# A change to a kernel

A Trainium2 kernel in raw Bass. Each change is traced through the code before it is run; then its result is given, and at the end why.

## The inputs

The reference program's inputs, by name, type and shape:

~~~text
x: float32 [3125, 128]
src: int32 [103125]
dst: int32 [103125]
edge_attr_32: float32 [103125, 32]
edge_attr_64: float32 [103125, 64]
edge_weight: float32 [103125]
L0_gnn_weight: float32 [128, 128]
L0_gnn_bias: float32 [128]
L1_gnn_rad_w0: float32 [64, 256]
L1_gnn_rad_b0: float32 [256]
L1_gnn_rad_w1: float32 [256, 128]
L1_gnn_rad_b1: float32 [128]
L1_gnn_sph_w0: float32 [32, 256]
L1_gnn_sph_b0: float32 [256]
L1_gnn_sph_w1: float32 [256, 128]
L1_gnn_sph_b1: float32 [128]
L1_gnn_wq: float32 [128, 128]
L1_gnn_wk: float32 [128, 128]
L1_gnn_wv: float32 [128, 128]
~~~

## The kernel

This version passes the check below. Parts that the changes do not touch are left out, as marked.

~~~python
from contextlib import ExitStack
import concourse.bass as bass
from concourse import mybir
P = 128
WIN = 42
PARTS = 3
DIGITS = 64
TILES = 4
GE = P * TILES
HEADS, HD = 8, 16
RAD, SPH, HID = 64, 32, 256
EPS = 1e-5
# ... lines 13 to 69 left out
def run_steps(eng, total, step, p=0, unroll=UNROLL, last=LAST):
    turns = (total - FIRST - last) // unroll
    assert FIRST + turns * unroll + last == total and turns > 0
    for c in range(FIRST):
        step(Step(c, p=p, total=total))
    with eng.Fori(0, turns) as i:
        for j in range(unroll):
            step(Step(FIRST + j, unroll, i, p, total))
    for c in range(total - last, total):
        step(Step(c, p=p, total=total))
# ... lines 80 to 83 left out
def build(nc, x, x_pad, src_idx, src_e, dst_e, dst_row, dst_first, cut_e, rad_t, sph_t, w_l0, b_l0, rad_w0, rad_b0,
# ... lines 85 to 102 left out
    assert (DEG_STEPS - FIRST - LAST) % UNROLL == 0
    CHUNKS = -(-NB // CHUNK)
    XS_DVE = 0, NB * 3 // 10, NB * 6 // 10
    XS_ACT = NB * 6 // 10, NB * 8 // 10, NB
    HI = NP // DIGITS
    with ExitStack() as ctx:
# ... lines 109 to 167 left out
        w0_raw = sb("w0_raw", [P, 2, HID])
        w0_hi = sb("w0_hi", [P, 2, HID], F32R)
        w0_lo = sb("w0_lo", [P, 2, HID], F32R)
# ... lines 171 to 238 left out
        s_whi = sem("s_whi")
# ... lines 240 to 242 left out
        s_pre = sem("s_pre")
        s_set = sem("s_set")
# ... lines 245 to 324 left out
        def passes(eng, sweep):
            return eng.value_load(passes_i[0:1, sweep - 1:sweep], min_val=1, max_val=(WINDOWS1, WINDOWS2)[sweep - 1])
        def steps1(eng, step, p):
            run_steps(eng, UNITS, step, p, UNROLL1, LAST1)
        def steps2(eng, step, p):
            run_steps(eng, UNITS, step, p, UNROLL2, LAST2)
# ... lines 331 to 337 left out
        def _(sp):
# ... lines 339 to 345 left out
            sp.wait_ge(s_pre, PRE.passes)
            n_pass1, n_pass2 = passes(sp, 1), passes(sp, 2)
            def load_features(m, mlp, group):
# ... lines 349 to 352 left out
                for j in range(2):
                    sp.dma_start(xraw[j * SPH:(j + 1) * SPH, k, 1, :], sph_t[:, ds(edge, GE)]).then_inc(mlp.s_x[k], 16)
# ... lines 355 to 376 left out
            with sp.Fori(0, n_pass1) as p:
# ... lines 378 to 385 left out
            def load_rows(pair):
                a, h = pair.slot(2), slice(2 * pair.slot(2), 2 * pair.slot(2) + 2)
# ... lines 388 to 418 left out
            for c in range(CHUNKS):
                n, rows = len(blocks(c)), slice(blocks(c)[0] * P, (blocks(c)[-1] + 1) * P)
# ... lines 421 to 423 left out
            for c in range(CHUNKS):
                n, rows = len(blocks(c)), slice(blocks(c)[0] * P, (blocks(c)[-1] + 1) * P)
# ... lines 426 to 456 left out
            with sp.Fori(0, n_pass2) as p:
# ... lines 458 to 461 left out
                sp.sem_inc(s_sp_pass, 1)
                first_loads(p + 1)
            for c in range(CHUNKS):
                sp.wait_ge(s_fnorm, blocks(c)[-1] + 1)
                full = [b for b in blocks(c) if (b + 1) * P <= N]
                if full:
                    sp.dma_start(out[full[0] * P:(full[-1] + 1) * P, :].rearrange("(b p) f -> p b f", p=P),
                                 nodes[:, full[0]:full[-1] + 1, :]).then_inc(s_out, 16)
            if N % P:
                sp.dma_start(out[N // P * P:N, :], nodes[0:N % P, N // P, :]).then_inc(s_out, 16)
            sp.wait_ge(s_out, 16 * (-(-(N // P) // CHUNK) + (1 if N % P else 0)))
        @block.gpsimd
        def _(pool):
            pool.iota(check[:, 0:KEYS], [[1, KEYS]], base=0, channel_multiplier=0,
                      allow_small_or_imprecise_dtypes=True).then_inc(s_const, 1)
            pool.wait_ge(s_const, 1)
            pool.tensor_copy(iota_key[:, :], check[:, 0:KEYS]).then_inc(s_const, 1)
            pool.memset(dig[:, :, COLS:DEG_STEPS * DEG_COLS, :], 255.0).then_inc(s_const, 1)
            pool.iota(iota_win[:, :], [[1, WIN]], base=0, channel_multiplier=0,
                      allow_small_or_imprecise_dtypes=True).then_inc(s_const, 1)
            pool.iota(iota_row[:, :, :], [[PARTS, WIN], [0, PARTS]], base=0, channel_multiplier=0,
                      allow_small_or_imprecise_dtypes=True).then_inc(s_const, 1)
            pool.memset(ones[:, :], 1.0).then_inc(s_const, 1)
            pool.memset(ident[:, :], 0.0).then_inc(s_const, 1)
            pool.wait_ge(s_const, 7)
            pool.affine_select(out=ident[:, :], in_=ident[:, :], compare_op=ALU.not_equal, fill=1.0, base=0,
                               pattern=[[-1, P]], channel_multiplier=1).then_inc(s_const, 1)
            pool.memset(acc[:, :], 0.0).then_inc(s_fill, 1)
            pool.memset(count[:, :], 0.0).then_inc(s_fill, 1)
            done = [0]
            def step(ins):
                done[0] += 1
                ins.then_inc(s_set, 1)
                return done[0]
            def step_wait(v):
                pool.wait_ge(s_set, v)
            pool.wait_ge(s_cast, CAST.dst)
            v = step(pool.tensor_tensor(rel[:, :].rearrange("p (g t) -> p g t", t=2 * TILES),
                                        dst_f[:, :].rearrange("p (g t) -> p g t", t=2 * TILES),
                                        base_f[:, :].unsqueeze(2).to_broadcast([P, PAIRS, 2 * TILES]), ALU.subtract))
            pool.wait_ge(s_cast, CAST.tile)
            step(pool.tensor_tensor(near[:, :], dst_f[:, COLS1:COLS], tile_f[:, :], ALU.subtract))
            whole = (DENSE - LEN1) // LEN
            rest = LEN1 + whole * LEN
            def spans(t):
                return t[:, LEN1:rest].rearrange("p (k t) -> p k t", t=LEN)
            step(pool.tensor_tensor(coff[:, 0:LEN1], tile_f[:, 0:LEN1], tile_f[:, 0:1].to_broadcast([P, LEN1]),
                                    ALU.subtract))
            step(pool.tensor_tensor(spans(coff), spans(tile_f), spans(tile_f)[:, :, 0:1].to_broadcast([P, whole, LEN]),
                                    ALU.subtract))
            v = step(pool.tensor_tensor(coff[:, rest:DENSE], tile_f[:, rest:DENSE],
                                        tile_f[:, rest:rest + 1].to_broadcast([P, DENSE - rest]), ALU.subtract))
            assert 2 + whole == SPANS
            step_wait(v)
            step(pool.tensor_copy(check[:, 0:COLS], rel[:, :]))
            step(pool.tensor_scalar(check[:, COLS:COLS + DENSE], near[:, :], (WIN - 0.4) / NARROW, None, ALU.mult))
            v = step(pool.tensor_scalar(check[:, COLS + DENSE:COLS + 2 * DENSE], coff[:, :],
                                        (WIN - 0.4) / (WIDE - NARROW + 1), None, ALU.mult))
            assert v == SET.rel, v
# ... lines 521 to 529 stand in the diff
                pool.sem_inc(s_go, 1)
                for t in range(TILES):
                    pool.indirect_dma_start(gath[:, k, t * width:(t + 1) * width], None, table,
                                            bass.IndirectOffsetOnAxis(ap=idx[:, pair.slot(4), j * TILES + t:j * TILES + t + 1], axis=0)
                                            ).then_inc(s_gath[k], 16)
            def sweep1(s):
                pool.wait_ge(s_idx1[s.slot(4)], s.round(4) * 16 + 16)
                for j in range(2):
                    if not s.before(2):
                        pool.wait_ge(s_sum1, (s - 2).tick + 1)
                    gather(s, j, s_idx1, s_gath1, gath1, xs_d, D)
            def sweep2(s):
                for pair in pairs2(s):
                    pool.wait_ge(s_idx2[pair.slot(4)], pair.round(4) * 16 + 16)
                    for j in range(2):
                        group = pair.sub(2, j, G)
                        if not group.before(RING2):
                            pool.wait_ge(s_msg, (group - RING2).tick + 1)
                        gather(pair, j, s_idx2, s_gath2, gath2, kv_d, 2 * D)
            def start_over(s_gath, groups, s_again):
                k = len(s_gath)
                pool.sem_inc(s_go, 1)
                pool.inc_swdge_sem(s_gath, [16 * TILES * ((groups + k - 1 - j) // k) for j in range(k)], mode="sub")
                pool.sem_inc(s_again, 1)
            with pool.Fori(0, n_pass1) as p:
                steps1(pool, sweep1, p)
                pool.wait_ge(s_acc1, p * UNITS + UNITS)
                start_over(s_gath1, 2 * UNITS, s_again[0])
            for c in range(CHUNKS):
# ... lines 559 to 564 stand in the diff
                pool.wait_ge(s_kvt[j], 16 * chunks_in(j, 4))
            with pool.Fori(0, n_pass2) as p:
                steps2(pool, sweep2, p)
                pool.wait_ge(s_acc2, p * PAIRS + PAIRS)
                start_over(s_gath2, G, s_again[1])
        @block.scalar
        def _(act):
            for j in range(2):
                act.dma_start(w0_raw[j * RAD:(j + 1) * RAD, 0, :], rad_w0).then_inc(s_wts, 16)
            for j in range(4):
                act.dma_start(w0_raw[j * SPH:(j + 1) * SPH, 1, :], sph_w0).then_inc(s_wts, 16)
            for j, b in enumerate((rad_b1, sph_b1)):
                act.dma_start(b1_rows[j:j + 1, :], b.rearrange("(o f) -> o f", o=1)).then_inc(s_wts, 16)
            for j, b in enumerate((rad_b0, sph_b0)):
                act.dma_start(b0[:, 2 * j:2 * j + 2], b.rearrange("(c p) -> p c", p=P),
                              allow_slow_non_contiguous=True).then_inc(s_wts, 16)
            for j, w in enumerate((rad_w1, sph_w1)):
                act.dma_start(w1[:, 2 * j:2 * j + 2, :], w.rearrange("(c p) f -> p c f", p=P)).then_inc(s_wts, 16)
            act.dma_start(w_l0_sb[:, :], w_l0).then_inc(s_wts, 16)
            act.dma_start(b_l0_sb[:, :], b_l0.partition_broadcast(P)).then_inc(s_wts, 16)
            for j, w in enumerate((wq, wk, wv)):
                act.dma_start(wqkv[:, j * D:(j + 1) * D], w).then_inc(s_wts, 16)
            act.dma_start(nodes[:, :, :], x_pad).then_inc(s_wts, 16)
            act.dma_start(cut[:, :], cut_e).then_inc(s_wts, 16)
            act.wait_ge(s_dst, 32)
            act.activation(base_f[:, :], base_bi[:, :], ACT.Copy).then_inc(s_cast, 1)
            act.activation(dst_f[:, :], dst_ei[:, :], ACT.Copy).then_inc(s_cast, 1)
            act.wait_ge(s_tile, 32)
            act.activation(tile_f[:, :], tile_i[:, :], ACT.Copy).then_inc(s_cast, 1)
            act.activation(relrow0[:, :, :], dst_rowi[:, :, :], ACT.Copy).then_inc(s_cast, 1)
            act.wait_ge(s_wts, WEIGHTS)
            act.activation(w0_hi[:, :, :], w0_raw[:, :, :], ACT.Copy).then_inc(s_whi, 1)
            act.activation(wqkv[:, 0:D], wqkv[:, 0:D], ACT.Copy, scale=1.0 / (HD ** 0.5 * AVG_NEIGHBORS)).then_inc(s_whi, 1)
            act.wait_ge(s_pre, PRE.deg)
            act.activation(dinv[:, :], dinv[:, :], ACT.Sqrt).then_inc(s_degp, 1)
            act.wait_ge(s_pre, PRE.dinv)
            for b in range(XS_ACT[0], NB):
                act.activation(xs_sb[:, b, :], nodes[:, b, :], ACT.Copy, scale=dinv[:, b:b + 1]).then_inc(s_xsa, 1)
            xs_rows = xs_d.rearrange("(b p) f -> p b f", p=P)
            for j in range(2):
                act.wait_ge(s_pre, PRE.xs + j)
                act.dma_start(xs_rows[:, XS_DVE[j]:XS_DVE[j + 1], :],
                              xs_sb[:, XS_DVE[j]:XS_DVE[j + 1], :]).then_inc(s_xs, 16)
                act.wait_ge(s_xsa, XS_ACT[j + 1] - XS_ACT[0])
                act.dma_start(xs_rows[:, XS_ACT[j]:XS_ACT[j + 1], :],
                              xs_sb[:, XS_ACT[j]:XS_ACT[j + 1], :]).then_inc(s_xs, 16)
            act.activation(low_f[:, :], half_i[:, 0, :], ACT.Copy).then_inc(s_cast, 1)
# ... lines 612 to 618 stand in the diff
            def seed_bias(w_ps, mlp):
                act.activation(w_ps.rearrange("p (t f) -> p t f", t=TILES),
                               b1_full[:, :].unsqueeze(1).to_broadcast([P, TILES, D]), ACT.Copy).then_inc(mlp.s_seed, 1)
            def split_hi(s, mlp):
                k = s.slot(mlp.ring)
                act.wait_ge(mlp.s_x[k], (s.round(mlp.ring) + 1) * 48)
                if not s.before(2):
                    act.wait_ge(mlp.s_l1, ((s - 2).tick + 1) * 4)
                act.activation(xsplit[0:RAD, s.slot(2), :, :], xraw[:, k, :, :], ACT.Copy).then_inc(mlp.s_hi, 1)
            def silu(s, mlp):
                hid_ps = hid1_ps if mlp is mlp1 else hid2_ps
                for c in range(4):
                    act.wait_ge(mlp.s_l1, s.tick * 4 + c + 1)
                    if c == 0 and not s.before(2):
                        act.wait_ge(mlp.s_w, (s - 2).tick + 1)
                    act.activation(hid[:, s.slot(2), c, :], hid_ps[s.sub(4, c, 4 * s.total).slot(len(hid_ps))][:, :], ACT.Silu,
                                   bias=b0[:, c:c + 1]).then_inc(mlp.s_silu, 1)
            def activate(s, mlp):
                if s.before(1):
                    split_hi(s, mlp)
                    split_hi(s + 1, mlp)
                    silu(s, mlp)
                if not s.is_last(2):
                    split_hi(s + 2, mlp)
                if not s.is_last():
                    silu(s + 1, mlp)
            def sweep1(s):
                activate(s, mlp1)
                act.wait_ge(mlp1.s_w, s.tick + 1)
                if not s.before(2):
                    act.wait_ge(s_wstore[s.slot(2)], ((s - 2).round(2) + 1) * 16)
                act.activation(w_sb[:, s.slot(2), :], w1_ps[0][:, :], ACT.Copy).then_inc(s_wcopy, 1)
                if not s.is_last():
                    act.wait_ge(s_wcopy, s.tick + 1)
                    seed_bias(w1_ps[0][:, :], mlp1)
                if s.c % SPAN == SPAN - 1:
                    clear_counts(s.span(SPANS) - 1)
                if s.is_last():
                    clear_counts(s.span(SPANS))
            def clear_counts(k):
                act.wait_ge(s_span, k.tick + 1)
                own = counts[:, k.slot(2), :, :]
                act.activation(own, own, ACT.Copy, scale=0.0).then_inc(s_zero, 1)
            with act.Fori(0, n_pass1) as p:
                steps1(act, sweep1, p)
                for j in range(2):
                    act.wait_ge(s_wstore[j], (p + 1) * 16 * ((UNITS + 1 - j) // 2))
                act.wait_ge(s_acc1, p * UNITS + UNITS)
            def root(c, s_var, s_std):
                act.wait_ge(s_var, c + 1)
                r = rstd[:, blocks(c)[0]:blocks(c)[-1] + 1]
                act.activation(r, r, ACT.Sqrt).then_inc(s_std, 1)
            def scaled(c, s_shift, s_norm):
                act.wait_ge(s_shift, c + 1)
                for b in blocks(c):
                    act.activation(nodes[:, b, :], nodes[:, b, :], ACT.Identity, bias=shift[:, b:b + 1],
                                   scale=rstd[:, b:b + 1]).then_inc(s_norm, 1)
            def copy_transposes(c):
                act.wait_ge(s_tr, c + 1)
                cols = slice(0, len(blocks(c)) * P)
                own = slice(blocks(c)[0] * P, (blocks(c)[-1] + 1) * P)
                act.activation(x_t[:, own], bank[2 + c % 2][:, cols], ACT.Copy).then_inc(s_trc, 1)
            def q_hi(c):
                cols = slice(0, len(blocks(c)) * D)
                act.wait_ge(s_projq, c + 1)
                if c >= 4:
                    act.wait_ge(s_qt[c % 4], 48 * (c // 4) + (48 if c % 4 == 1 else 0))
                act.activation(q_parts[:, c % 4, 0, cols], bank[4 + c % 2][:, cols], ACT.Copy).then_inc(s_hi, 1)
            def q_mid(c):
                cols = slice(0, len(blocks(c)) * D)
                act.wait_ge(s_rest, c + 1)
                act.activation(q_parts[:, c % 4, 1, cols], q_rest[:, c % 2, cols], ACT.Copy).then_inc(s_mid, 1)
            def copy_kv(c):
                if c >= 4:
                    act.wait_ge(s_kvt[c % 4], c // 4 * 16)
                for b in blocks(c)[::2]:
                    n = min(2, NB - b)
                    act.wait_ge(s_proj, b + n)
                    act.activation(kv_out[:, c % 4, b % CHUNK:b % CHUNK + n, :].rearrange("p b f -> p (b f)"),
                                   bank[6 + b // 2 % 2][:, 0:n * 2 * D], ACT.Copy).then_inc(s_projc, 1)
            root(0, s_var, s_std)
            root(1, s_var, s_std)
            scaled(0, s_shift, s_norm)
            for c in range(CHUNKS + 1):
                if c < CHUNKS:
                    copy_transposes(c)
                if c + 1 < CHUNKS:
                    scaled(c + 1, s_shift, s_norm)
                if c >= 1:
                    copy_kv(c - 1)
                if c + 2 < CHUNKS:
                    root(c + 2, s_var, s_std)
            for c in range(CHUNKS + 1):
                if c < CHUNKS:
                    q_hi(c)
                if c >= 1:
                    q_mid(c - 1)
            def sweep2(s):
                first = s.sub(4, 0, G)
                for j, m in enumerate(mlps2(s)):
                    activate(m, mlp2)
                    if not m.before(1) and not m.is_last():
# ... lines 721 to 726 stand in the diff
            root(0, s_fvar, s_fstd)
            root(1, s_fvar, s_fstd)
            for c in range(CHUNKS):
                scaled(c, s_fshift, s_fnorm)
                if c + 2 < CHUNKS:
                    root(c + 2, s_fvar, s_fstd)
        @block.tensor
        def _(pe):
            b1_wide = b1_rows[:, :].unsqueeze(1).to_broadcast([2, TILES, D])
            def count_src(s):
                b = s.slot(4)
                pe.wait_ge(s_hot, s.n + 1)
                for t in range(DEG_COLS):
                    half = t % 2 * DIGITS
                    mm = pe.matmul(bank[1][half:half + DIGITS, 0:HI], lo_hot[:, b, t, :], hi_hot[:, b, t, :],
                                   start=(isinstance(s.n, int) and s.n == 0 and t < 2),
                                   stop=(isinstance(s.n, int) and s.n == DEG_STEPS - 1 and t >= DEG_COLS - 2),
                                   skip_group_check=True)
                mm.then_inc(s_degmm, 1)
            run_steps(pe, DEG_STEPS, count_src)
            pe.wait_ge(s_wts, WEIGHTS)
            pe.wait_ge(s_const, 8)
            pe.matmul(bank[4][:, :], ones[0:2, :], b1_wide, start=True, stop=True).then_inc(s_bias, 1)
            pe.wait_ge(s_pre, PRE.viol)
            pe.matmul(bank[0][:, 0:1], ones[:, :], small[:, 2:3], start=True, stop=True).then_inc(s_viol, 1)
# ... lines 752 to 758 stand in the diff
                k = len(hid_ps)
                if 0 in chunks:
                    pe.wait_ge(mlp.s_lo, s.tick + 1)
                for c in chunks:
                    if not s.before(1) or c >= k:
                        pe.wait_ge(mlp.s_silu, s.tick * 4 + c + 1 - k)
                    to = hid_ps[s.sub(4, c, 4 * s.total).slot(k)][:, :]
                    m, cols = c // 2, slice((c % 2) * P, (c % 2) * P + P)
                    mm = pe.matmul(to, w0_hi[:, m, cols], xsplit[:, b, m, :], start=True, stop=(m == 1))
                    if m == 0:
                        mm = pe.matmul(to, w0_lo[:, m, cols], xsplit[:, b, m, :], start=False, stop=True)
                    mm.then_inc(mlp.s_l1, 1)
            def layer2(s, mlp, w_ps, chunks=range(4)):
                b = s.slot(2)
                seeded = 1 if mlp is mlp1 else 2
                if 0 in chunks:
                    if s.before(seeded):
                        pe.matmul(w_ps[:, :], ones[0:2, :], b1_wide, start=True, stop=False, skip_group_check=True)
                    else:
                        earlier = Step(s.c - seeded, s.unroll, s.i, s.p, s.total - seeded)
                        pe.wait_ge(mlp.s_seed, earlier.tick + 1)
                for c in chunks:
                    pe.wait_ge(mlp.s_silu, s.tick * 4 + c + 1)
                    for t in range(TILES):
                        mm = pe.matmul(w_ps[:, t * D:(t + 1) * D], hid[:, b, c, t * P:(t + 1) * P], w1[:, c, :],
                                       start=False, stop=(c == 3), skip_group_check=True)
                if 3 in chunks:
                    mm.then_inc(mlp.s_w, 1)
            def add_tile(rows, b, k):
                first = k if k + 2 < 2 * TILES else k - 2
                at = 2 * WIN - (k - first) * WIN
                return pe.matmul(bank[7][:, at:at + 3 * WIN], rows,
                                 onehot[:, b, first:first + 3, :].rearrange("p t n -> p (t n)"), start=(k == 0),
                                 stop=(k == 2 * TILES - 1), skip_group_check=True)
            def sum1(s):
                b = s.slot(2)
                pe.wait_ge(s_hot1, s.tick + 1)
                if not s.before(1):
                    pe.wait_ge(s_acc1, s.tick)
                if s.c % SPAN == SPAN - 1:
                    pe.wait_ge(s_wide, (s.span(SPANS) - 1).tick + 1)
                if s.is_last():
                    pe.wait_ge(s_wide, s.span(SPANS).tick + 1)
                for j in range(2):
                    k = 2 * b + j
                    pe.wait_ge(s_gath1[k], (s.turn(2) + 1) * 16 * TILES)
                    for t in range(TILES):
                        mm = add_tile(gath1[:, k, t * D:(t + 1) * D], b, j * TILES + t)
                mm.then_inc(s_sum1, 1)
            def count_batch(s, j):
                batch = s.sub(BATCHES, j, BATCHES * (UNITS - 1))
                pe.wait_ge(s_batch, batch.tick + 1)
                if not batch.before(2):
                    pe.wait_ge(s_add, (batch - 2).tick * 2 + 2)
                for t in range(2):
                    mm = pe.matmul(count_ps[j % 2][:, t * KEYS:(t + 1) * KEYS], low_hot[:, 2 * j + t, :],
                                   key_hot[:, 2 * j + t, :], start=True, stop=True, skip_group_check=True)
                mm.then_inc(s_count, 1)
# ... lines 817 to 844 left out
            with pe.Fori(0, n_pass1) as p:
# ... lines 846 to 895 left out
            def expand_q(g):
# ... lines 897 to 902 left out
                for t in range(TILES):
                    to, edges = q_ps[j][:, t * D:(t + 1) * D], slice(t * P, (t + 1) * P)
# ... lines 905 to 948 left out
            with pe.Fori(0, n_pass2) as p:
# ... lines 950 to 956 left out
                    mm = pe.transpose(bank[c % 2][:, at:at + P], acc[:, b * P:(b + 1) * P], ident[:, :])
                mm.then_inc(s_ftr, 1)
        @block.vector
        def _(dve):
            done = [0]
            def pre(ins):
                done[0] += 1
                ins.then_inc(s_pre, 1)
                return done[0]
            def pre_wait(v):
                dve.wait_ge(s_pre, v)
            def pair_bcast(row):
                return row.unsqueeze(2).to_broadcast([P, PAIRS, 2 * TILES])
            def by_pair(t):
                return t.rearrange("p (g t) -> p g t", t=2 * TILES)
            dve.wait_ge(s_const, 3)
            dve.wait_ge(s_src, 16)
            pre(dve.tensor_scalar(dig_i[:, 0, :], src_i[:, :], DIGITS - 1, None, ALU.bitwise_and))
            v = pre(dve.tensor_scalar(dig_i[:, 1, :], src_i[:, :], DIGITS.bit_length() - 1, None, ALU.logical_shift_right))
            pre_wait(v)
            v = pre(dve.tensor_copy(dig[:, :, 0:COLS, :], dig_i[:, :, :].unsqueeze(3).to_broadcast([P, 2, COLS, 2])))
            pre_wait(v)
            def hots(s):
                b = s.slot(4)
                if not s.before(4):
                    dve.wait_ge(s_degmm, (s - 4).n + 1)
                for j, (hot, w) in enumerate(((lo_hot, DIGITS), (hi_hot, HI))):
                    shape = [P, DEG_COLS, w // 2, 2]
                    digits = dig[:, j, ds(s.n * DEG_COLS, DEG_COLS), :].unsqueeze(2).to_broadcast(shape)
                    values = iota_key[:, 0:w].rearrange("p (a k) -> p a k", k=2).unsqueeze(1).to_broadcast(shape)
                    last = dve.tensor_tensor(hot[:, b, :, :].rearrange("p t (a k) -> p t a k", k=2), digits, values,
                                             ALU.is_equal)
                last.then_inc(s_hot, 1)
            run_steps(dve, DEG_STEPS, hots)
            pre(dve.tensor_scalar(half_i[:, 0, :], src_i[:, COLS1:COLS], LO - 1, None, ALU.bitwise_and))
            v = pre(dve.tensor_scalar(half_i[:, 1, :], src_i[:, COLS1:COLS], LO.bit_length() - 1, None, ALU.logical_shift_right))
            assert v == PRE.half, v
            dve.wait_ge(s_degmm, DEG_STEPS)
            for own, half in ((deg, 0), (deg_odd, DIGITS)):
                by_half = bank[1][half:half + DIGITS, 0:HI].rearrange("p (b h) -> p h b", h=2)
                pre(dve.tensor_copy(own[0:DIGITS, :], by_half[:, 0, :]))
                v = pre(dve.tensor_copy(own[DIGITS:P, :], by_half[:, 1, :]))
            pre_wait(v)
            v = pre(dve.tensor_tensor(deg[:, :], deg[:, :], deg_odd[:, :], ALU.add))
            pre_wait(v)
            v = pre(dve.tensor_scalar(dinv[:, :], deg[:, :], 1.0, None, ALU.max))
            assert v == PRE.deg, v
            dve.wait_ge(s_degp, 1)
            v = pre(dve.reciprocal(dinv[:, :], dinv[:, :]))
            pre_wait(v)
            v = pre(dve.scalar_tensor_tensor(out=dinv[:, :], in0=deg[:, :], scalar=0.5, in1=dinv[:, :],
                                             op0=ALU.is_gt, op1=ALU.mult))
            assert v == PRE.dinv, v
            dve.wait_ge(s_wts, WEIGHTS)
            pre_wait(v)
            for j in range(2):
                own = slice(XS_DVE[j], XS_DVE[j + 1])
                v = pre(dve.tensor_tensor(xs_sb[:, own, :], nodes[:, own, :],
# ... lines 1015 to 1027 stand in the diff
            pre_wait(v)
            v = pre(dve.tensor_scalar(small[:, 0:1], small[:, 0:1], WIN - 0.5, None, ALU.is_gt))
            pre_wait(v)
            v = pre(dve.scalar_tensor_tensor(out=small[:, 2:3], in0=small[:, 1:2], scalar=-0.1, in1=small[:, 0:1],
                                             op0=ALU.is_lt, op1=ALU.add))
            assert v == PRE.viol, v
            dve.wait_ge(s_viol, 1)
            v = pre(dve.tensor_scalar(small[:, 3:4], bank[0][:, 0:1], 0.5, None, ALU.is_lt))
            pre_wait(v)
            pre(dve.tensor_scalar(passes_i[:, 0:1], small[0:1, 3:4], float(1 - WINDOWS1), float(WINDOWS1),
                                  ALU.mult, ALU.add))
# ... lines 1039 to 1045 stand in the diff
            pre(dve.tensor_scalar(span_f[:, :], span_f[:, :], small[0:1, 3:4], None, ALU.mult))
            pre(dve.tensor_scalar(coff_i[:, :], coff[0:1, :], small[0:1, 3:4], None, ALU.mult))
            pre(dve.tensor_scalar(small[:, 5:6], small[:, 3:4], float(WIN - NARROW), float(NARROW), ALU.mult, ALU.add))
            v_t = pre(dve.tensor_scalar(tile_f[:, :], tile_f[:, :], small[:, 3:4], None, ALU.mult))
            pre_wait(v)
            pre(dve.tensor_tensor(by_pair(rel0[:, :]), by_pair(dst_f[:, :]), pair_bcast(base_f[:, :]), ALU.subtract))
            pre_wait(v_rb)
            pre(dve.tensor_scalar(relrow0[:, :, :], relrow0[:, :, :], small[0:PAIRS, 4:5], None, ALU.subtract))
            pre_wait(v_t)
            pre(dve.tensor_tensor(near[:, :], dst_f[:, COLS1:COLS], tile_f[:, :], ALU.subtract))
            v = pre(dve.memset(off[:, :], 0.0))
            pre_wait(v)
            n_pass1 = passes(dve, 1)
            def start_pass1(p):
                own = slice(0, COLS1)
                dve.tensor_scalar(base_i[:, :], base_f[0:1, :], off[0:1, 0:1], None, ALU.add).then_inc(s_pass1, 1)
                dve.tensor_scalar(span_i[:, :], span_f[:, :], off[0:1, 0:1], None, ALU.add).then_inc(s_pass1, 1)
                dve.tensor_scalar(rel[:, own], rel0[:, own], off[:, 0:1], None, ALU.subtract).then_inc(s_pass1, 1)
                dve.tensor_scalar(key[:, :], near[:, :], off[:, 0:1], None, ALU.subtract).then_inc(s_pass1, 1)
                dve.wait_ge(s_pass1, p * PASS1 + 4)
                dve.tensor_scalar(check[:, own], rel[:, own], small[:, 5:6], 1024.0, ALU.is_ge, ALU.mult).then_inc(s_pass1, 1)
                dve.tensor_scalar(check[:, COLS:COLS + DENSE], key[:, :], float(NARROW), 1024.0, ALU.is_ge, ALU.mult).then_inc(s_pass1, 1)
                dve.tensor_scalar(check[:, COLS + DENSE:COLS + 2 * DENSE], key[:, :], 0.0, -1024.0, ALU.is_lt,
                                  ALU.mult).then_inc(s_pass1, 1)
                dve.tensor_scalar(off[:, :], off[:, :], float(NARROW), None, ALU.add).then_inc(s_pass1, 1)
                dve.tensor_tensor(key[:, :], key[:, :], hi8[:, :], ALU.add).then_inc(s_pass1, 1)
                dve.wait_ge(s_pass1, p * PASS1 + 9)
                dve.tensor_tensor(rel[:, own], rel[:, own], check[:, own], ALU.add).then_inc(s_pass1, 1)
                dve.tensor_tensor(key[:, :], key[:, :], check[:, COLS:COLS + DENSE], ALU.add).then_inc(s_pass1, 1)
                dve.wait_ge(s_pass1, p * PASS1 + 11)
                dve.tensor_tensor(key[:, :], key[:, :], check[:, COLS + DENSE:COLS + 2 * DENSE], ALU.add).then_inc(s_pass1, 1)
                dve.wait_ge(s_pass1, p * PASS1 + PASS1)
            def next_rows():
                dve.tensor_scalar(relrow[:, :, :], relrow0[:, :, :], off[0:PAIRS, 0:1], float(PARTS),
                                  ALU.subtract, ALU.mult).then_inc(s_rows, 1)
            def start_pass2(p):
                dve.tensor_scalar(base_i[:, :], base_f[0:1, :], off[0:1, 0:1], None, ALU.add).then_inc(s_pass2, 1)
                dve.tensor_scalar(rel[:, :], rel0[:, :], off[:, 0:1], None, ALU.subtract).then_inc(s_pass2, 1)
                dve.wait_ge(s_pass2, p * PASS2 + 2)
                dve.tensor_scalar(off[:, :], off[:, :], float(WIN), None, ALU.add).then_inc(s_pass2, 1)
                dve.wait_ge(s_pass2, p * PASS2 + PASS2)
            def one_hot(s):
                at = rel[:, ds(s.n * 2 * TILES, 2 * TILES)].unsqueeze(2).to_broadcast([P, 2 * TILES, WIN])
                nodes_in = iota_win[:, :].unsqueeze(1).to_broadcast([P, 2 * TILES, WIN])
                return dve.tensor_tensor(onehot[:, s.slot(2), :, :], at, nodes_in, ALU.is_equal)
            def split_lo(s, mlp):
                dve.wait_ge(mlp.s_hi, s.tick + 1)
                k, b = s.slot(mlp.ring), s.slot(2)
                for m in range(2):
                    for half in (slice(0, GE // 2), slice(GE // 2, GE)):
                        last = dve.tensor_tensor(xsplit[RAD:P, b, m, half], xraw[:, k, m, half],
                                                 xsplit[0:RAD, b, m, half].bitcast(F32), ALU.subtract)
                last.then_inc(mlp.s_lo, 1)
            def load(row, first, n, most):
                _, values = nc.values_load_multi_w_load_instructions(
                    row[0:1, ds(first, n)], engines=[mybir.EngineType.DVE], min_val=0, max_val=most,
                    skip_runtime_bounds_check_because="the rows hold node numbers and offsets checked against the width")
                return values
            def add_window(base, width, ps, s_sum, value, s_acc, tick):
# ... lines 1105 to 1166 left out
            with dve.Fori(0, n_pass1) as p:
# ... lines 1168 to 1171 left out
            def statistics(c, row, s_row, rows_done, s_bn, s_mv):
                own = blocks(c)
                for b in range(own[0], own[-1] + 3):
                    if b in own:
                        row(b)
                    if b - 1 in own:
                        dve.wait_ge(s_row, rows_done(b - 1))
                        dve.bn_stats(stats[:, b - 1, :], nodes[:, b - 1, :]).then_inc(s_bn, 1)
                    if b - 2 in own:
                        dve.wait_ge(s_bn, b - 1)
                        dve.bn_aggr(meanvar[:, b - 2, :], stats[:, b - 2, :]).then_inc(s_mv, 1)
            def variance(c, s_mv, s_var):
                own = slice(blocks(c)[0], blocks(c)[-1] + 1)
                dve.wait_ge(s_mv, own.stop)
                dve.tensor_scalar(rstd[:, own], meanvar[:, own, 1], EPS, None, ALU.add).then_inc(s_var, 1)
            def inverse(c, s_std, s_inv):
                own = slice(blocks(c)[0], blocks(c)[-1] + 1)
                dve.wait_ge(s_std, c + 1)
                dve.reciprocal(rstd[:, own], rstd[:, own]).then_inc(s_inv, 1)
# ... lines 1191 to 1198 left out
            def scale_and_shift(c, s_std, s_inv, s_shift):
                own = slice(blocks(c)[0], blocks(c)[-1] + 1)
                inverse(c, s_std, s_inv)
                dve.wait_ge(s_inv, c + 1)
                dve.scalar_tensor_tensor(out=shift[:, own], in0=meanvar[:, own, 0], scalar=-1.0, in1=rstd[:, own],
                                         op0=ALU.mult, op1=ALU.mult).then_inc(s_shift, 1)
            def rest_of_q(c):
                cols = slice(0, len(blocks(c)) * D)
# ... lines 1207 to 1209 left out
                dve.tensor_tensor(q_rest[:, c % 2, cols], bank[4 + c % 2][:, cols], q_parts[:, c % 4, 0, cols],
                                  ALU.subtract).then_inc(s_rest, 1)
            def low_of_q(c):
                cols = slice(0, len(blocks(c)) * D)
                dve.wait_ge(s_mid, c + 1)
                dve.tensor_tensor(q_parts[:, c % 4, 2, cols], q_rest[:, c % 2, cols], q_parts[:, c % 4, 1, cols],
                                  ALU.subtract).then_inc(s_lo, 1)
# ... lines 1217 to 1231 left out
            v_off = pre(dve.memset(off[:, :], 0.0))
# ... lines 1233 to 1311 left out
                if not last:
                    one_hot_t(g + 3)
                times_cutoff(g)
                message(g)
                times_w(g + 1, m=m[0])
                if not last:
                    times_k(g + 2)
                head_sums(g + 1)
                if not s.before(1):
                    add_pair(pairs[0] - 1, bases[0])
                times_cutoff(g + 1)
                if not last:
                    one_hot(pairs[1])
                message(g + 1)
                if last:
                    add_pair(pairs[0], bases[1])
                    return
                split_lo(m[2] + 1, mlp2)
                one_hot_t(g + 4)
                times_w(g + 2, m=m[1])
                times_k(g + 3)
                head_sums(g + 2)
                add_pair(pairs[0], bases[-1])
                times_cutoff(g + 2)
                one_hot_t(g + 5)
                message(g + 2)
                if not s.is_last(2):
                    split_lo(m[2] + 2, mlp2)
                    one_hot_t(g + 6)
                one_hot(pairs[1] + 1)
                times_k(g + 4)
            pre_wait(v_off)
            n_pass2 = passes(dve, 2)
            dve.wait_ge(s_clear, 1)
            dve.wait_ge(s_part, 16)
            with dve.Fori(0, n_pass2) as p:
                start_pass2(p)
                steps2(dve, sweep2, p)
                dve.wait_ge(s_relrow, p * 16 + 16)
                next_rows()
                dve.wait_ge(s_acc2, p * PAIRS + PAIRS)
                dve.wait_ge(s_again[1], p + 1)
            def layer1_row(b):
                if b % CHUNK == 0:
                    c = b // CHUNK
                    rows = nodes[:, b:blocks(c)[-1] + 1, :].rearrange("p b f -> p (b f)")
                    dve.wait_ge(s_ftr, c + 1)
                    dve.tensor_tensor(rows, rows, bank[c % 2][:, 0:len(blocks(c)) * D], ALU.add).then_inc(s_frow, 1)
            for c in range(CHUNKS):
                statistics(c, layer1_row, s_frow, lambda b: b // CHUNK + 1, s_fbn, s_fmv)
                variance(c, s_fmv, s_fvar)
                if c >= 1:
                    scale_and_shift(c - 1, s_fstd, s_finv, s_fshift)
            scale_and_shift(CHUNKS - 1, s_fstd, s_finv, s_fshift)
PASS1 = 12
PASS2 = 3
class PRE:
    half = 5
# ... lines 1370 to 1381 stand in the diff
    all = 6
def _pad(a, n, fill):
    import numpy as np
    out = np.full((n,) + a.shape[1:], fill, a.dtype)
    out[:a.shape[0]] = a
    return out
def kernel(**inputs):
    import numpy as np
    import concourse.bacc as bacc
    from concourse.bass_utils import run_bass_kernel_spmd
    a = {k: np.asarray(v) for k, v in inputs.items()}
    n, e = a["x"].shape[0], a["src"].shape[0]
    groups = -(-e // GE)
    groups += groups % 2
    ep, nb = groups * GE, -(-n // P)
    src, dst = _pad(a["src"], ep, n), _pad(a["dst"], ep, n)
    cut = _pad(a["edge_weight"], ep, 0)
    def columns(v):
        return np.ascontiguousarray(v.reshape(-1, P).T)
    arrays = {
        "x": a["x"],
        "x_pad": np.ascontiguousarray(_pad(a["x"], nb * P, 0).reshape(nb, P, -1).transpose(1, 0, 2)),
        "src_idx": columns(src).reshape(P, groups, TILES),
        "src_e": columns(src),
        "dst_e": columns(dst),
        "dst_row": dst.reshape(groups, GE),
        "dst_first": np.ascontiguousarray(dst.reshape(-1, 2 * GE)[:, 0]).reshape(1, -1),
        "cut_e": columns(cut),
        "rad_t": np.ascontiguousarray(_pad(a["edge_attr_64"], ep, 0).T),
        "sph_t": np.ascontiguousarray(_pad(a["edge_attr_32"], ep, 0).T),
        "w_l0": a["L0_gnn_weight"], "b_l0": a["L0_gnn_bias"],
        "wq": a["L1_gnn_wq"], "wk": a["L1_gnn_wk"], "wv": a["L1_gnn_wv"],
    }
    for m in ("rad", "sph"):
        for w in ("w0", "b0", "w1", "b1"):
            arrays[f"{m}_{w}"] = a[f"L1_gnn_{m}_{w}"]
    nc = bacc.Bacc("TRN2", target_bir_lowering=False, num_devices=1)
    args = {k: nc.dram_tensor(f"in_{k}", v.shape, mybir.dt.from_np(v.dtype), kind="ExternalInput").ap()
            for k, v in arrays.items()}
    args["out"] = nc.dram_tensor("out_0", a["x"].shape, F32, kind="ExternalOutput").ap()
    build(nc, **args)
    r = run_bass_kernel_spmd(nc, [{f"in_{k}": v for k, v in arrays.items()}], core_ids=[0])
    return r.results[0]["out_0"]
~~~

## The check

Each version is built for the chip and then run in the instruction-level simulator with its race detector on. The run must end, and the outputs must be finite and agree with the reference within bounds. A version can fail by a data race, a semaphore race, a deadlock, NaN or inf, wrong values, a read of memory that it has not written, or a refusal by the build. The simulator fills memory that was never written with NaN and refuses most reads of bytes that still belong to an earlier tile.

## Change 1, to the kernel above

~~~diff
--- before.py
+++ after.py
@@ -521,9 +521,16 @@
             step(pool.tensor_copy(span_f[0:1, 0:1], tile_f[0:1, 0:1]))
             step(pool.tensor_copy(span_f[0:1, 1:1 + whole], spans(tile_f)[0:1, :, 0]))
             v = step(pool.tensor_copy(span_f[0:1, 1 + whole:2 + whole], tile_f[0:1, rest:rest + 1]))
-            assert v == SET.all, v
+            assert v == SET.spans, v
+            pool.wait_ge(s_whi, 1)
+            v = step(pool.tensor_tensor(w0_lo[:, :, :], w0_raw[:, :, :], w0_hi[:, :, :].bitcast(F32), ALU.subtract))
+            step_wait(v)
+            for j in (1, 3):
+                own = slice(j * SPH, (j + 1) * SPH)
+                v = step(pool.tensor_tensor(w0_hi[own, 1, :], w0_raw[own, 1, :], w0_hi[own, 1, :].bitcast(F32), ALU.subtract))
+            assert v == SET.w0, v
             pool.wait_ge(s_pre, PRE.passes)
-            n_pass1, n_pass2 = passes(pool, 1), passes(pool, 2)
+            n_pass1 = passes(pool, 1)
             pool.wait_ge(s_xs, 64)
             def gather(pair, j, s_idx, s_gath, gath, table, width):
                 k = pair.sub(2, j, 2 * pair.total).slot(len(s_gath))
@@ -559,6 +566,7 @@
                 own = nodes[:, blocks(c)[0]:blocks(c)[-1] + 1, :]
                 pool.tensor_tensor(own, own, b_l0_sb[:, :].unsqueeze(1).to_broadcast([P, len(blocks(c)), D]),
                                    ALU.add).then_inc(s_biased, 1)
+            n_pass2 = passes(pool, 2)
             pool.wait_ge(s_conv, CHUNKS)
             pool.memset(acc[:, :], 0.0).then_inc(s_clear, 1)
             for j in range(4):
@@ -612,7 +620,7 @@
             act.activation(hi8[:, :], half_i[:, 1, :], ACT.Copy, scale=float(NARROW)).then_inc(s_cast, 1)
             act.activation(table[:, :], b0[:, 0:1], ACT.Silu).then_inc(s_table, 1)
             act.wait_ge(s_pre, PRE.passes)
-            n_pass1, n_pass2 = passes(act, 1), passes(act, 2)
+            n_pass1 = passes(act, 1)
             act.wait_ge(s_bias, 1)
             act.activation(b1_full[:, :], bank[4][:, 0:D], ACT.Copy).then_inc(s_biasc, 1)
             act.wait_ge(s_biasc, 1)
@@ -721,6 +729,7 @@
                         group = first + (j or -1)
                         act.wait_ge(s_qkw, group.tick + 1)
                         seed_bias(w2_ps[(m - 1).slot(2)][:, :], mlp2)
+            n_pass2 = passes(act, 2)
             with act.Fori(0, n_pass2) as p:
                 steps2(act, sweep2, p)
                 act.wait_ge(s_acc2, p * PAIRS + PAIRS)
@@ -752,7 +761,7 @@
             pe.wait_ge(s_pre, PRE.passes)
             n_pass1, n_pass2 = passes(pe, 1), passes(pe, 2)
             pe.wait_ge(s_whi, 2)
-            pe.wait_ge(s_pre, PRE.w0)
+            pe.wait_ge(s_set, SET.w0)
             pe.wait_ge(s_biasc, 1)
             def layer1(s, mlp, chunks=range(4)):
                 b, hid_ps = s.slot(2), hid1_ps if mlp is mlp1 else hid2_ps
@@ -1015,13 +1024,6 @@
                                           dinv[:, own].unsqueeze(2).to_broadcast([P, own.stop - own.start, D]),
                                           ALU.mult))
                 assert v == PRE.xs + j, v
-            dve.wait_ge(s_whi, 1)
-            v = pre(dve.tensor_tensor(w0_lo[:, :, :], w0_raw[:, :, :], w0_hi[:, :, :].bitcast(F32), ALU.subtract))
-            pre_wait(v)
-            for j in (1, 3):
-                own = slice(j * SPH, (j + 1) * SPH)
-                v = pre(dve.tensor_tensor(w0_hi[own, 1, :], w0_raw[own, 1, :], w0_hi[own, 1, :].bitcast(F32), ALU.subtract))
-            assert v == PRE.w0, v
             dve.wait_ge(s_set, SET.rel)
             pre(dve.tensor_reduce(small[:, 0:1], check, AX.X, ALU.max))
             v = pre(dve.tensor_reduce(small[:, 1:2], check, AX.X, ALU.min))
@@ -1039,7 +1041,7 @@
             v = pre(dve.tensor_scalar(passes_i[:, 1:2], small[0:1, 3:4], float(1 - WINDOWS2), float(WINDOWS2),
                                       ALU.mult, ALU.add))
             assert v == PRE.passes, v
-            dve.wait_ge(s_set, SET.all)
+            dve.wait_ge(s_set, SET.spans)
             dve.wait_ge(s_cast, CAST.all)
             v = pre(dve.tensor_scalar(base_f[:, :], base_f[:, :], small[:, 3:4], None, ALU.mult))
             v_rb = pre(dve.tensor_scalar(small[0:PAIRS, 4:5], relrow0[:, 0, 0:1], small[0:PAIRS, 3:4], None, ALU.mult))
@@ -1370,12 +1372,12 @@
     deg = 11
     dinv = 13
     xs = 14
-    w0 = 18
-    viol = 22
-    passes = 25
+    viol = 19
+    passes = 22
 class SET:
     rel = 8
-    all = 11
+    spans = 11
+    w0 = 14
 class CAST:
     dst = 2
     tile = 3
~~~

### Trace

1. The hunks, in order.
- Pool set-up: the assert becomes `SET.spans`. A wait on `s_whi` is added, then one subtract into `w0_lo`, a self-wait, and two subtracts into `w0_hi` rows, ending at `SET.w0`. `n_pass2` is no longer loaded here.
- Pool after the bias adds: `n_pass2 = passes(pool, 2)`.
- ACT set-up: only `n_pass1` is loaded.
- ACT before the second Fori: `n_pass2` is loaded.
- PE: `s_pre >= PRE.w0` becomes `s_set >= SET.w0`.
- DVE: the `s_whi` wait and three subtracts are removed.
- DVE: `SET.all` becomes `SET.spans`.
- Constants: `w0` leaves PRE, `viol` becomes 19, `passes` becomes 22. SET gains `spans = 11` and `w0 = 14`.

2. Pool's count. `assert v == SET.rel` fixes 8. The three `span_f` copies are 9, 10 and 11, so `SET.spans` holds. The `w0_lo` subtract is 12. The loop `for j in (1, 3)` gives 13 and 14, so `assert v == SET.w0, v` holds.

3. DVE's count. The assert on `PRE.xs + j` gives 14 for j=0 and 15 for j=1. The removed block was 16, 17 and 18. The two `tensor_reduce` are now 16 and 17, the `is_gt` is 18, and the `scalar_tensor_tensor` is 19, equal to `viol`. The read of `bank[0]` is 20 and the two writes of `passes_i` are 21 and 22, equal to `passes`. Lower names (`half` 5, `deg` 11, `dinv` 13) precede the removal. Later DVE waits use returned values such as `v_rb`, `v_t` and `v_off`, which shift with the counter.

4. Does Pool read `w0_raw` and `w0_hi` after they are written? `w0_raw` comes from six DMAs that increment `s_wts`. ACT runs `act.wait_ge(s_wts, WEIGHTS)` and then the Copy into `w0_hi` with `.then_inc(s_whi, 1)`. The second `s_whi` increment belongs to the following ACT instruction, the scaling of `wqkv`. Could it meet `pool.wait_ge(s_whi, 1)` before the first? The Trainium skill's page on PSUM calls the ScalarE queue strict FIFO and says that engine-attached updates fire on completion; the first increment is the `w0_hi` copy's. Pool's wait therefore covers the copy and, through ACT's wait, the DMAs. This read is ordered.

5. Order inside Pool's three new instructions. Number 12 reads all of `w0_hi`; 13 and 14 overwrite parts of it. The GPSIMD reference warns that consecutive Pool instructions are no barrier between the eight cores. `step_wait(v)` with v = 12 stands between them, so the overwrite cannot reach a value still being read. Instruction 13 covers partitions 32 to 63 and 14 covers 96 to 127, both at m = 1. Their partitions are disjoint, so no wait is needed between them. Each has output and `in1` on identical elements, so no shifted overlap exists. The start partitions 32 and 96 are inside 128, and every 16-partition core slice is whole.

6. Is Pool allowed these operands? All three tensors are SBUF, so the no-PSUM rule is not touched. Inputs are fp32 or a bitcast to F32; the output is F32R, as when DVE wrote it. Pool already runs `tensor_tensor` with `ALU.subtract` in fp32. Whether a Pool write to a float32r output rounds as DVE's does is something the Trainium skill does not say. The arithmetic is an fp32 subtraction, and the destination tile still carries the F32R dtype under which the matmul reads it. A residual question about builder acceptance remains, with no printed line against it.

7. Could 12 be counted in place of 11 at DVE's `wait_ge(s_set, SET.spans)`? Instructions 9 to 11 are issued and then 12 follows after an `s_whi` wait, without a wait for 11. If completions were swapped, DVE could scale `span_f` too early. The PSUM page states a strict FIFO for GpSimdE, while the GPSIMD page lets a core begin its next share early. An instruction completes only once all eight cores have signalled, and each core handles its shares in order. Thus 12 cannot have all eight signals before 11 has them, and value 11 means that copies 9 to 11 are done. The same argument covers 8 at `SET.rel`.

8. PE's first use. PE runs `pe.wait_ge(s_whi, 2)` and `pe.wait_ge(s_set, SET.w0)` before `layer1` can be issued. Fourteen is the total of all printed `step` increments, so PE needs each one, including both `w0_hi` halves. `layer1` reads `w0_hi[:, m, cols]` and `w0_lo[:, m, cols]` only afterwards. Nothing printed writes either buffer later.

9. Waits that went with the removed DVE block. `dve.wait_ge(s_whi, 1)` also implied that ACT's first four casts were complete. Before using `base_f` or `relrow0`, DVE still has `dve.wait_ge(s_cast, CAST.all)`. The reductions need only `check`, covered by `s_set >= 8`. The lost `pre_wait` ordered nothing but the w0 writes and the finished `xs_sb` products, whose printed readers use `PRE.xs + j`. For `small`, `pre_wait(v)` with v = 17 follows the reductions, and 18 is waited for before 19.

10. Can the new wait form a cycle? Pool now waits for `s_whi` 1 before `PRE.passes`. ACT reaches that copy after waits on `s_dst`, `s_tile` and `s_wts`; these are incremented by 16s, as loads are, and printed loads on ACT precede them. ACT needs nothing from Pool's instructions 12 to 14 to reach it. DVE reaches 22 using `s_const`, `s_src`, `s_degmm`, `s_degp`, `s_wts`, `s_set >= 8` and `s_viol`; Pool has issued its share of these before the new wait. PE supplies `s_viol` ahead of its `SET.w0` wait. The graph is acyclic.

11. Does the read of `w0_raw` after `PRE.passes` matter? Earlier its readers ended by DVE's count 18; now Pool may still be reading while SP starts sweep loads. Those printed loads target `xraw`, and `w0_raw` has its own `sb(...)` line. Lines 171 to 238 are left out, but no printed line aliases it.

12. The moved `value_load`s. ACT and Pool both pass `wait_ge(s_pre, PRE.passes)` first, and the semaphore only grows in printed code. `passes_i` is written by counts 21 and 22 alone. DVE itself loads `passes(dve, 2)` late, just before its second sweep, so the buffer is live then. Each `n_pass2` is first used by the Fori after its assignment: on ACT it is assigned on the line before, outside `sweep2`; on Pool before the `s_conv` wait. Pool's `start_over` takes neither count.

13. Weighing. All counts agree, the hazards are covered, and no cycle appears. The riskiest new access is the in-place overwrite of `w0_hi` on Pool after the full read for `w0_lo`; `step_wait(v)` closes it, and `pe.wait_ge(s_set, SET.w0)` closes the consumer side. The small remaining doubt is Pool writing float32r. The forecast is that this version passes.

Verdict before the run: it passes the check (chance of passing: 88 in 100).

### Result

The version failed with a data race.

~~~text
RaceCondition: Serialization hazard (Pool instruction with Q7 core 0 reading SBUF partitions 32-47 then Pool instruction with Q7 core 2 reading SBUF partitions 32-47): the earlier instruction is Pool instruction #28 and engine Pool is only synchronized with Pool instructions through #27 when the current instruction issues; two Q7 cores both reading, or both writing, the same 16 SBUF partitions at the same time can corrupt data and hang the Pool engine (seen on trn2 hardware). Make the Pool engine wait for the earlier instruction's completion before it issues the current one.
Earlier instruction:
I-1797 :  PL TensorTensor wait:S[s_set]>=12 out=[dt.float32r@w0_hi_set+16640:[[512, 32], [1, 256]]] in=[dt.float32@w0_raw_set+16640:[[512, 32], [1, 256]], dt.float32@w0_hi_set+16640:[[512, 32], [1, 256]]] op=AluOpType.subtract  update:S[s_set]++1
Current instruction:
I-1825 :  PL DMACopy out=[dt.float32@arena_set:[[8192, 128], [1, 128]]] in=[dt.float32@xs_d_set:[[128, 3200], [1, 128]], dt.int32@idx_set:[[32, 128], [1, 1]], R[Pool_last_index_1823]] queue=qPoolDynamic mode=Copy oob_is_err=True cce_op=AluOpType.bypass single_packet=False ant_dge_precooked=False  update:S[s_gath1_0]+=16
~~~

## Trying a fix

The message names Pool instruction #28, the `w0_hi[own, 1, :]` subtract for `j = 1`: offset 16640 is 32 * 512 + 256, so partition 32, m = 1. Its wait `s_set>=12` covers #27, the `w0_lo` subtract. Q7 cores are counted from the operand's start partition, so core 0 reads partitions 32 to 47. The current instruction, the first `indirect_dma_start` of `gather`, reads `idx` over 128 partitions, where core 2 serves 32 to 47. No Pool wait between them covers `s_set` 13 or 14; `PRE.passes`, `s_xs` and the index wait do not need them. The added `for j in (1, 3)` loop set this off; its `j = 3` subtract at partition 96 has the same exposure. A repair must wait for both before later Pool work. Directly after the loop, one wait for 14 does so.

~~~diff
--- before.py
+++ after.py
@@ -530,4 +530,5 @@
                 v = step(pool.tensor_tensor(w0_hi[own, 1, :], w0_raw[own, 1, :], w0_hi[own, 1, :].bitcast(F32), ALU.subtract))
             assert v == SET.w0, v
+            step_wait(v)
             pool.wait_ge(s_pre, PRE.passes)
             n_pass1 = passes(pool, 1)
~~~

All fourteen increments of `s_set` are needed for the wait, so both offset subtracts finish before any gather is issued. The two subtracts themselves use disjoint partitions, and the full-width one before them is already waited for. No count changes. Pool waits only for its own issued work, so no cycle arises. What remains is a second fault hidden by the first, such as a left-out line that relied on DVE's removed waits; nothing printed points to one. Chance of passing: 90 in 100.

The patched version passed the check.

The run confirms that Pool's wait for count 14 removes the reported hazard and that no second fault shows in the simulator; the patched version was not run on a chip. The patch cures the fault and keeps all of the change. That the index wait does not need counts 13 and 14 rested on left-out lines; the message bears it out.

## Why change 1 failed

Two Pool instructions in which different Q7 cores both read, or both write, the same 16 partitions need a Pool wait between them; the message states this rule. `pe.wait_ge(s_set, SET.w0)` orders PE, not Pool. Before the change DVE did these subtracts, and Pool's last printed steps touched `span_f[0:1, ...]`, where core 0 keeps its own partitions. A chip is exposed too: the message reports corruption and a Pool hang seen on trn2.

The trace in hindsight. Step 5 went wrong. It said "The start partitions 32 and 96 are inside 128, and every 16-partition core slice is whole" and took whole slices as harmless without asking which core serves them. It compared the three subtracts only with each other.

No step compared the subtracts with the `pool.indirect_dma_start` in `gather`. Step 8 closed the consumer side on PE, and step 13 repeated that as sufficient; its "the hazards are covered" is false.

Step 6's doubt about a Pool write to float32r is settled for the build and simulator: the message shows the instruction built with that output, and the patched version passed. The recounts of 14, 19 and 22 in steps 2 and 3 are right.

To carry over. When partition-sliced work moves to Pool, work out which Q7 core serves each slice from its start partition, and check that Pool itself waits for that work before its next instruction or gather in which a different core reads the 16 partitions that the work reads, or writes those that it writes; a wait on the consuming engine does not do this.
